# A change to a kernel

A Trainium2 kernel in raw Bass. Each change is traced through the code before it is run; then its result is given, and at the end why.

## The inputs

From the reference program:

~~~python
kernel_name = 'mk_seq_preln_d2_jaxref_r8_9b059a'
~~~

The reference program's inputs, by name, type and shape:

~~~text
L0_attn_x: bfloat16 [1, 2048, 256]
L0_attn_W_qkv: bfloat16 [256, 768]
L0_attn_b_qkv: bfloat16 [768]
L0_attn_W_out: bfloat16 [256, 256]
L0_attn_b_out: bfloat16 [256]
L0_ffn_router_w: float32 [2048, 256]
L0_ffn_router_b: float32 [2048]
L0_ffn_expert_w: float32 [8, 256, 256]
L0_ffn_expert_b: float32 [8, 256]
L1_attn_d_kv_w: float32 [64, 256]
L1_attn_d_kv_b: float32 [64]
L1_attn_u_k_w: float32 [2048, 64]
L1_attn_u_k_b: float32 [2048]
L1_attn_u_v_w: float32 [2048, 64]
L1_attn_u_v_b: float32 [2048]
L1_attn_d_q_w: float32 [64, 256]
L1_attn_d_q_b: float32 [64]
L1_attn_u_q_w: float32 [2048, 64]
L1_attn_u_q_b: float32 [2048]
L1_attn_qr_w: float32 [1024, 64]
L1_attn_qr_b: float32 [1024]
L1_attn_out_w: float32 [256, 2048]
L1_attn_out_b: float32 [256]
L1_ffn_SU_ug: float32 [256]
L1_ffn_SU_dp: float32 [1024]
L1_ffn_Wscale_ug: float32 [2048]
L1_ffn_Wscale_dp: float32 [256]
L1_ffn_W_up: float32 [1024, 256]
L1_ffn_W_gate: float32 [1024, 256]
L1_ffn_W_down: float32 [256, 1024]
~~~

## The kernel

This version passes the check below. Parts that the changes do not touch are left out, as marked.

~~~python
# ... lines 1 to 8 stand in the diff
AX_X = mybir.AxisListType.X
P = 128
BANK = 512
EPS = 1e-5
MASKED = -1e30
class Chain:
    def __init__(self, sem):
        self.sem, self.n = sem, 0
    def next(self):
        self.n += 1
        return self.n
# ... lines 20 to 26 left out
def decoder_two_layers(nc, x_in, wq0, bq0, wk0, bk0, wv, bv, wout, bout, rwT, ewT, eb3, c_pick,
# ... lines 28 to 30 left out
    T, D = x_in.shape[1], x_in.shape[2]
    NT, KD, NB = T // P, D // P, T // BANK
    NH, HD = 16, 16
    E, O = 8, D
    EO = E * O
    C, DH = 64, 128
    INTER = wupT.shape[1]
    NI = INTER // P
    pe, dve, act, pool, sp = nc.tensor, nc.vector, nc.scalar, nc.gpsimd, nc.sync
    top = ExitStack()
    def sb(ctx, name, shape, dt=F32):
# ... lines 42 to 52 stand in the diff
    identb = sb(top, "identb", [P, P], BF16)
    x2 = sb(top, "x2", [P, NT, D])
    stats = sb(top, "stats", [P, NT, 6])
    mv = sb(top, "mv", [P, NT, 2])
    rstd = sb(top, "rstd", [P, NT])
    pmax = sb(top, "pmax", [P, 4])
    nmax = sb(top, "nmax", [P, 2])
    den = sb(top, "den", [P, 2, 4])
    rden = sb(top, "rden", [P, 2])
    def norm_vector(x, h, var_ready, root_ready, rows_ready):
# ... lines 63 to 65 left out
        dve.wait_ge(dve_step.sem, dve_step.next())
# ... lines 67 to 83 left out
    def turn_tensor(h, idn, dt, rows_ready, turned, by_vector, by_scalar):
        per = 4 if dt == F32 else 8
        groups = turn_jobs(per)
        for g, group in enumerate(groups):
            bank = psT[g % 2][:, :] if dt == F32 else psTb[g % 2]
# ... lines 89 to 96 left out
    def turn_vector(hT, dt, turned, by_vector):
        per = 4 if dt == F32 else 8
        for g, group in enumerate(turn_jobs(per)):
            bank = psT[g % 2][:, :] if dt == F32 else psTb[g % 2]
# ... lines 101 to 104 left out
    def turn_scalar(hT, dt, turned, by_scalar):
        per = 4 if dt == F32 else 8
        for g, group in enumerate(turn_jobs(per)):
            bank = psT[g % 2][:, :] if dt == F32 else psTb[g % 2]
# ... lines 109 to 119 left out
        L = ExitStack()
# ... lines 121 to 143 left out
        N = ExitStack()
# ... lines 145 to 153 left out
        half = (slice(0, 64), slice(64, P))
        loaded, loaded_moe = sem("a_loaded"), sem("a_loaded_moe")
        var_ready, root_ready, rows_ready = sem("a_var"), sem("a_root"), sem("a_rows")
        turned, by_vector, by_scalar = sem("a_turned"), sem("a_byv"), sem("a_bys")
# ... lines 158 to 162 left out
        row_max, shift_turned, shift_taken = sem("a_row_max"), sem("a_shift_turned"), sem("a_shift_taken")
        q_copied, shifted = sem("a_q_copied"), sem("a_shifted")
        score_ready, exp_done = sem("a_score_ready"), sem("a_exp_done")
        pv_done, pv_taken, normed = sem("a_pv_done"), sem("a_pv_taken"), sem("a_normed")
        ct_ready, ct_taken = sem("a_ct_ready"), sem("a_ct_taken")
        out_ready, out_taken = sem("a_out_ready"), sem("a_out_taken")
# ... lines 169 to 499 left out
        def sync():
            sp.dma_start(ident[:, :], c_ident).then_inc(loaded, 16)
            sp.dma_start(x1[:, :, :], x_in[0].rearrange("(t p) d -> p t d", p=P)).then_inc(loaded, 16)
            sp.dma_start(maskf[:, :], c_mask).then_inc(loaded, 16)
            sp.dma_start(rf[:, :, :], rwT.rearrange("(k p) n -> p k n", p=P)).then_inc(loaded_moe, 16)
            sp.dma_start(ef[:, :, :], ewT.rearrange("(k p) n -> p k n", p=P)).then_inc(loaded_moe, 16)
            sp.dma_start(bf[:, :], eb3).then_inc(loaded_moe, 16)
            sp.dma_start(pick[:, :, :], c_pick).then_inc(loaded_moe, 16)
# ... lines 508 to 515 left out
    def mixture():
        L = ExitStack()
# ... lines 518 to 530 left out
        turned, by_vector, by_scalar = sem("m_turned"), sem("m_byv"), sem("m_bys")
# ... lines 532 to 622 left out
        def scalar():
# ... lines 624 to 644 left out
            def scale_experts(t):
# ... lines 646 to 648 left out
                for e in range(E // 2, E):
                    bank = (psO, psP)[e // 2 - 2]
                    act.wait_ge(expert_ready, 4 * t + e // 2 + 1)
                    act.activation(scaled[:, e - E // 2, :], bank[:, (e % 2) * O:(e % 2 + 1) * O], ACT.Copy,
                                   scale=csum[:, t % 2, e:e + 1]).then_inc(scaled_ready, 1)
# ... lines 654 to 663 left out
        def gpsimd():
# ... lines 665 to 675 left out
            def add_scaled(t):
                pool.wait_ge(mixed, t + 1)
                pool.wait_ge(above, 2 * min(t + 2, NT))
                for e in range(E // 2):
# ... lines 680 to 682 left out
                    pool.tensor_tensor(x2[:, t, :], x2[:, t, :], scaled[:, e, :], ALU.add).then_inc(added, 1)
# ... lines 684 to 688 left out
        vector()
        scalar()
        tensor()
        gpsimd()
# ... lines 693 to 712 stand in the diff
            outw_s = sb(N, "outw_s", [P, NH, D])
            uv_s = sb(N, "uv_s", [P, NH, C])
            buv_s = sb(N, "buv_s", [P, NH])
            outb_s = sb(N, "outb_s", [P, D])
            blat_s = sb(N, "blat_s", [P, 1])
            dlat_s = sb(N, "dlat_s", [P, KD, P])
            uq_s = sb(N, "uq_s", [P, NH, C])
            uk_s = sb(N, "uk_s", [P, NH, C])
            bq_s = sb(N, "bq_s", [P, NH])
            qr_s = [sb(N, f"qr_s{r}", [P, NH, C]) for r in range(2)]
# ... lines 723 to 728 stand in the diff
            lat_ready, lat_split = sem("l_lat_ready"), sem("l_lat_split")
            kv_ready, kv_taken = sem("l_kv_ready"), sem("l_kv_taken")
            bt_ready, bt_by_vector, bt_by_scalar = sem("l_bt_ready"), sem("l_bt_v"), sem("l_bt_a")
            buv_ready, fold_ready, fold_taken, beta_ready = (sem("l_buv"), sem("l_fold"), sem("l_fold_taken"), sem("l_beta"))
            FIRST, MORE = 6 * 16, 13 * 16
            def sync():
                sp.dma_start(dlat_s[:, :, :], dlatT.rearrange("(k p) n -> p k n", p=P)).then_inc(loaded_first, 16)
                sp.dma_start(blat_s[:, :], blat).then_inc(loaded_first, 16)
                sp.dma_start(uq_s[:, :, :], uq.rearrange("(h p) n -> p h n", p=P)).then_inc(loaded_more, 16)
                sp.dma_start(uk_s[:, :, :], uk.rearrange("(h p) n -> p h n", p=P)).then_inc(loaded_more, 16)
                sp.dma_start(bq_s[:, :], bq).then_inc(loaded_more, 16)
                for r, src in enumerate((qr1T, qr2T)):
                    for rows in (rotary, latent):
# ... lines 742 to 748 stand in the diff
                sp.dma_start(uv_s[:, :, :], uv.rearrange("(h p) n -> p h n", p=P)).then_inc(loaded_first, 16)
                sp.dma_start(buv_s[:, :], buv).then_inc(loaded_first, 16)
                sp.dma_start(outb_s[:, :], outb.partition_broadcast(P)).then_inc(loaded_first, 16)
            def tensor():
                pe.wait_ge(loaded_first, FIRST)
                turn_tensor(hC, ident[:, :], F32, rows_ready, turned, by_vector, by_scalar)
                for j in range(NB):
                    for k in range(KD):
# ... lines 757 to 768 stand in the diff
                    if h >= 2:
                        pe.wait_ge(taken, h // 2)
                    pe.matmul(bank[0:C, 0:D], uv_s[:, h, :], outw_s[:, h, :], start=True, stop=True).then_inc(bt_ready, 1)
                for h in range(NH):
                    ins = pe.matmul(psP[:, 0:D], buv_s[:, h:h + 1].broadcast_to([P, P]), outw_s[:, h, :],
                                    start=(h == 0), stop=(h == NH - 1))
                ins.then_inc(buv_ready, 1)
                pe.wait_ge(loaded_more, MORE)
                pe.wait_ge(bt_by_vector, NH // 2)
                pe.wait_ge(bt_by_scalar, NH // 2)
                pe.wait_ge(kv_taken, NT // 4)
# ... lines 780 to 785 left out
                for h in range(NH):
                    ins = pe.matmul(psP[0:C, h:h + 1], uk_s[:, h, :], bq_s[:, h:h + 1], start=True, stop=True)
                ins.then_inc(beta_ready, 1)
            def vector():
# ... lines 790 to 814 stand in the diff
                dve.wait_ge(dve_step.sem, dve_step.next())
                for t in range(NT):
                    ins = dve.tensor_tensor(x2[:, t, :], x2[:, t, :], outb_s[:, :], ALU.add)
                ins.then_inc(dve_step.sem, 1)
# ... lines 819 to 830 stand in the diff
                    dve.wait_ge(fold_ready, g + 1)
                    heads = slice(8 * g, 8 * g + 8)
                    src = psT[g][0:C, :].rearrange("p (h c) -> p h c", c=C)
                    dve.tensor_copy(fold_hi[:, heads, :], src).then_inc(dve_step.sem, 1)
                    dve.wait_ge(dve_step.sem, dve_step.next())
                    dve.tensor_tensor(fold_lo[:, heads, :], src, fold_hi[:, heads, :].bitcast(F32),
# ... lines 837 to 855 stand in the diff
            tensor()
# ... lines 857 to 882 stand in the diff
            i = n % NT
            return i - 1 if 1 <= i <= 12 and n // NT + 1 < NH else None
        def rotated_by(head, p):
# ... lines 886 to 905 stand in the diff
                    pe.wait_ge(rotated, rotated_by(head, piece))
                pe.wait_ge(weights_in, 11 * (head + 1))
                if kind < 2:
                    pe.matmul(psP[:, :], wr_lo[kind][:, :], lat_hi[:, cols], start=True, stop=False)
                    pe.matmul(psP[:, :], wr_hi[kind][:, :], lat_lo[:, cols], start=False, stop=False)
                    pe.matmul(psP[:, :], wr_hi[kind][:, :], lat_hi[:, cols], start=False, stop=True).then_inc(piece_ready, 1)
                else:
                    fl2, fh2 = (w[:, :, :].rearrange("p a n -> p (a n)") for w in (fl, fh))
# ... lines 914 to 948 stand in the diff
                    return
                pe.wait_ge(ctx_taken, n + 1)
# ... lines 951 to 985 stand in the diff
            ins.then_inc(filled, 1)
            def rotate(head, piece):
                j, kind = divmod(piece, 3)
                cols = slice(j * BANK, (j + 1) * BANK)
                dve.wait_ge(piece_ready, 12 * head + piece + 1)
                if head or j:
                    dve.wait_ge(joined, 28 * head + 7 * (j - 1) + 6)
                dve.scalar_tensor_tensor(out=rot[kind][:, :], in0=psP[:, :], scalar=br[kind][:, head:head + 1],
                                         in1=trig[:, kind, cols], op0=ALU.add, op1=ALU.mult).then_inc(rotated, 1)
# ... lines 995 to 1026 stand in the diff
            for piece in range(12):
                if piece % 3 < 2:
# ... lines 1029 to 1082 stand in the diff
                act.wait_ge(out_ready, n + 1)
                act.wait_ge(inverted, n + 1)
                if n:
                    act.wait_ge(out_added, n)
# ... lines 1087 to 1108 stand in the diff
                done = 11 * head
                for r in range(2):
                    for w, src in ((wr_hi[r], qr_hi[r]), (wr_lo[r], qr_lo[r])):
                        for rows in (rotary, latent):
                            pool.tensor_copy(w[rows, rows], src[rows, head, :]).then_inc(weights_in, 1)
                            done += 1
                            pool.wait_ge(weights_in, done)
                for w, src in ((fh, fold_hi), (fl, fold_lo)):
                    pool.tensor_copy(w[:, :, :], src[:, head:head + 1, :].broadcast_to([C, 2, C])).then_inc(weights_in, 1)
                    done += 1
# ... lines 1119 to 1134 stand in the diff
                            pool.wait_ge(joined, done)
                        pool.tensor_tensor(lo, whole[rotary, :], hi.bitcast(F32), ALU.subtract).then_inc(joined, 1)
                        done += 1
# ... lines 1138 to 1148 stand in the diff
                pool.wait_ge(out_taken, n + 1)
                pool.tensor_tensor(x2[:, n % NT, :], x2[:, n % NT, :], part[:, :], ALU.add).then_inc(out_added, 1)
                pool.wait_ge(out_added, n + 1)
            pool.wait_ge(filled, 1)
# ... lines 1153 to 1170 stand in the diff
        hD = sb(L, "hD", [P, NT, D])
        hDT = [sb(L, f"hDT{q}", [P, KD, T], F32R) for q in range(2)]
        had = sb(L, "had", [P, 2, P])
        wug = sb(L, "wug", [P, 2, KD, INTER])
        wdn = sb(L, "wdn", [P, NI, D])
# ... lines 1176 to 1188 left out
        butterflied, turned, h_high, h_low = sem("f_butterfly"), sem("f_turned"), sem("f_h_high"), sem("f_h_low")
        down_ready, down_taken = sem("f_down_ready"), sem("f_down_taken")
        gate_ready, silu_done, inner_done = sem("f_gate"), sem("f_silu"), sem("f_inner")
        out_ready, out_added = sem("f_out"), sem("f_out_added")
# ... lines 1193 to 1197 left out
        def sync():
            sp.dma_start(had[:, :, :], c_had.rearrange("s p n -> p s n")).then_inc(loaded, 16)
            for u, w in enumerate((wupT, wgateT)):
                sp.dma_start(wug[:, u, :, :], w.rearrange("(k p) n -> p k n", p=P)).then_inc(loaded, 16)
            sp.dma_start(wdn[:, :, :], wdownT.rearrange("(k p) n -> p k n", p=P)).then_inc(loaded, 16)
            sp.dma_start(su1[:, :], su_ug).then_inc(loaded, 16)
            sp.dma_start(su2[:, :], su_dp).then_inc(loaded, 16)
            sp.dma_start(wsc[:, :, :], ws_ug).then_inc(loaded, 16)
            sp.dma_start(wsd[:, :], ws_dp.partition_broadcast(P)).then_inc(loaded, 16)
            for t in range(NT):
                sp.wait_ge(out_added, t + 1)
                sp.dma_start(out[0, t * P:(t + 1) * P, :], ot[:, t % 2, :]).then_inc(stored[t % 2], 16)
            sp.wait_ge(stored[0], 16 * (NT // 2))
            sp.wait_ge(stored[1], 16 * (NT // 2))
        def tensor():
            pe.wait_ge(loaded, LOADS)
            n = 0
            for u in range(2):
                for k in range(KD):
                    for c in range(INTER // BANK):
                        bank = psS[:, (n % 4) * BANK:(n % 4 + 1) * BANK]
# ... lines 1219 to 1303 left out
        def scalar():
# ... lines 1305 to 1319 left out
            for c in range(NB):
                for m in range(NI):
# ... lines 1322 to 1325 left out
                    act.activation(sg[:, b, :], psS[:, (2 * b + 1) * BANK:(2 * b + 2) * BANK], ACT.Silu,
                                   scale=wsc[:, 1, m:m + 1]).then_inc(silu_done, 1)
        def gpsimd():
            pool.wait_ge(loaded, LOADS)
            src, dst, done = wdn, wdnH, 0
            for h in halvings:
# ... lines 1332 to 1337 left out
                src, dst = dst, src
# ... lines 1339 to 1342 left out
        gpsimd()
        L.close()
    first_attention()
    mixture()
# ... lines 1347 to 1352 stand in the diff
    import concourse.bacc as bacc
    from concourse.bass_utils import run_bass_kernel_spmd as run
    a = {k: np.asarray(v) for k, v in inputs.items()}
    T, D = a["L0_attn_x"].shape[1:]
    NH, HD, C, DH, E = 16, 16, 64, 128, 8
# ... lines 1358 to 1361 left out
    for name, w, b1 in (("q", W[:, 0:D], b[0:D]), ("k", W[:, D:2 * D], b[D:2 * D])):
        cols = np.zeros((D, NH // 2, 2, 64), w.dtype)
        cols[..., 0:HD] = w.reshape(D, NH // 2, 2, HD)
        rows = np.zeros((NH // 2, 2, 64), w.dtype)
# ... lines 1366 to 1423 left out
~~~

## The check

Each version is built for the chip and then run in the instruction-level simulator with its race detector on. The run must end, and the outputs must be finite and agree with the reference within bounds. A version can fail by a data race, a semaphore race, a deadlock, NaN or inf, wrong values, a read of memory that it has not written, or a refusal by the build. The simulator fills memory that was never written with NaN and refuses most reads of bytes that still belong to an earlier tile. The race detector takes semaphore waits and drains, with what follows from them, as order. Queue order serves between TensorE's matmuls and transposes, except in the row-tile case below; on another engine it does not order a compute instruction's write after an earlier compute instruction's read, whatever the distance. It also counts as data races, when nothing orders them, two engines on one PSUM bank and 32-partition quadrant, reads included; two matmuls from different row tiles of one tiling mode into one bank and quadrant; and two Pool instructions in which different Q7 cores both read or both write the same 16 partitions, the cores being counted from each operand's start partition. A wait on an engine's compute instruction covers its earlier compute instructions. Most reads of SBUF or PSUM bytes last written under another tensor's name are refused, padding included.

## Change 1, to the kernel above

~~~diff
--- before.py
+++ after.py
@@ -1,8 +1,10 @@
 from contextlib import ExitStack
 import concourse.bass as bass
+import numpy as np
 from concourse import mybir
 F32 = mybir.dt.float32
 BF16 = mybir.dt.bfloat16
+F16 = mybir.dt.float16
 F32R = mybir.dt.float32r
 ACT = mybir.ActivationFunctionType
 ALU = mybir.AluOpType
@@ -42,11 +44,12 @@
         return ctx.enter_context(nc.sbuf_tensor(name, shape, dt))
     def sem(name):
         return top.enter_context(nc.semaphore(name))
-    psS = top.enter_context(nc.psum_tensor("psS", [P, 4 * BANK], F32))
-    psT = [top.enter_context(nc.psum_tensor(f"psT{i}", [P, BANK], F32)) for i in range(2)]
-    psO = top.enter_context(nc.psum_tensor("psO", [P, BANK], F32))
-    psP = top.enter_context(nc.psum_tensor("psP", [P, BANK], F32))
-    psTb = [t[:, :].bitcast(BF16) for t in psT]
+    def eight_banks(ctx, use):
+        single = [ctx.enter_context(nc.psum_tensor(f"{n}{use}", [P, w * BANK], F32))
+                  for n, w in (("psS", 4), ("psT", 1), ("psU", 1), ("psO", 1), ("psP", 1))]
+        return single[0], single[1:3], single[3], single[4], [t[:, :].bitcast(BF16) for t in single[1:3]]
+    eight = ExitStack()
+    psS, psT, psO, psP, psTb = eight_banks(eight, 0)
     dve_step = Chain(sem("dve_step"))
     pool_step = Chain(sem("pool_step"))
     ident = sb(top, "ident", [P, P])
@@ -693,20 +696,22 @@
         nc.all_engine_barrier()
         L.close()
     def second_attention():
+        nonlocal psS, psT, psO, psP, psTb, eight
         L = ExitStack()
-        SLOTS = NH + 1
         SCALE = float(DH + C) ** -0.5
+        LIFT = 14.0
+        KV_TOP = 1024.0
         latent, rotary = slice(C, 2 * C), slice(0, C)
         lat_hi = sb(L, "lat_hi", [P, T], F32R)
         lat_lo = sb(L, "lat_lo", [P, T], F32R)
-        kv_both = sb(L, "kv_both", [P, NT, 2 * C], F32R)
-        BT = sb(L, "BT", [P, SLOTS, D])
-        fold_hi = sb(L, "fold_hi", [C, SLOTS, C], F32R)
-        fold_lo = sb(L, "fold_lo", [C, SLOTS, C], F32R)
-        beta = sb(L, "beta", [P, SLOTS])
-        qr_hi = [sb(L, f"qr_hi{r}", [P, SLOTS, C], F32R) for r in range(2)]
-        qr_lo = [sb(L, f"qr_lo{r}", [P, SLOTS, C], F32R) for r in range(2)]
-        br = [sb(L, f"br{r}", [P, SLOTS]) for r in range(2)]
+        kv16 = sb(L, "kv16", [P, NT, 2 * C], F16)
+        BT = sb(L, "BT", [P, NH, D])
+        fold_hi = sb(L, "fold_hi", [C, NH, C], F32R)
+        fold_lo = sb(L, "fold_lo", [C, NH, C], F32R)
+        beta = sb(L, "beta", [P, NH])
+        qr_hi = [sb(L, f"qr_hi{r}", [P, NH, C], F32R) for r in range(2)]
+        qr_lo = [sb(L, f"qr_lo{r}", [P, NH, C], F32R) for r in range(2)]
+        br = [sb(L, f"br{r}", [P, NH]) for r in range(2)]
         trig = sb(L, "trig", [P, 2, T])
         def fold_weights():
             N = ExitStack()
@@ -723,6 +728,9 @@
             hC = sb(N, "hC", [P, NT, D])
             hCT = sb(N, "hCT", [P, KD, T])
             latf = sb(N, "latf", [P, T])
+            lats = sb(N, "lats", [P, T])
+            top_kv = sb(N, "top_kv", [P, 2])
+            kv_unit = sb(N, "kv_unit", [P, 2])
             loaded_first, loaded_more = sem("l_first"), sem("l_more")
             var_ready, root_ready, rows_ready = sem("l_var"), sem("l_root"), sem("l_rows")
             turned, by_vector, by_scalar = sem("l_turned"), sem("l_byv"), sem("l_bys")
@@ -742,7 +750,7 @@
                         sp.dma_start(qr_s[r][rows, :, :], src).then_inc(loaded_more, 16)
                 for r, src in enumerate((br1, br2)):
                     for rows in (rotary, latent):
-                        sp.dma_start(br[r][rows, 0:NH], src).then_inc(loaded_more, 16)
+                        sp.dma_start(br[r][rows, :], src).then_inc(loaded_more, 16)
                 for rows in (rotary, latent):
                     sp.dma_start(trig[rows, :, :], c_trig.rearrange("r p n -> p r n")).then_inc(loaded_more, 16)
                 sp.dma_start(outw_s[:, :, :], outwT.rearrange("(h p) n -> p h n", p=P)).then_inc(loaded_first, 16)
@@ -757,12 +765,12 @@
                         ins = pe.matmul(psS[:, j * BANK:(j + 1) * BANK], dlat_s[:, k, :], hCT[:, k, j * BANK:(j + 1) * BANK],
                                         start=(k == 0), stop=(k == KD - 1))
                 ins.then_inc(lat_ready, 1)
-                pe.wait_ge(lat_split, 1)
+                pe.wait_ge(lat_split, 2)
                 for g in range(NT // 4):
                     if g:
                         pe.wait_ge(kv_taken, g)
                     for m in range(4):
-                        ins = pe.transpose(psT[0][:, m * P:(m + 1) * P], latf[:, (4 * g + m) * P:(4 * g + m + 1) * P], ident[:, :])
+                        ins = pe.transpose(psT[0][:, m * P:(m + 1) * P], lats[:, (4 * g + m) * P:(4 * g + m + 1) * P], ident[:, :])
                     ins.then_inc(kv_ready, 1)
                 for h in range(NH):
                     bank, taken = ((psO, bt_by_vector), (psT[1], bt_by_scalar))[h % 2]
@@ -790,25 +798,35 @@
                 norm_vector(x2, hC, var_ready, root_ready, rows_ready)
                 dve.wait_ge(loaded_first, FIRST)
                 turn_vector(hCT, F32, turned, by_vector)
+                dve.memset(lats[rotary, :], 0.0)
                 dve.wait_ge(lat_ready, 1)
                 dve.tensor_scalar(latf[:, :], psS[:, :], blat_s[:, 0:1], None, ALU.add).then_inc(dve_step.sem, 1)
                 dve.wait_ge(dve_step.sem, dve_step.next())
+                dve.tensor_reduce(top_kv[latent, 0:1], latf[latent, :], AX_X, ALU.max, apply_absolute_value=True).then_inc(dve_step.sem, 1)
                 dve.tensor_copy(lat_hi[:, :], latf[:, :]).then_inc(dve_step.sem, 1)
-                dve.wait_ge(dve_step.sem, dve_step.next())
+                dve_step.next()
+                dve.wait_ge(dve_step.sem, dve_step.next())
+                dve.tensor_scalar(kv_unit[latent, 0:1], top_kv[latent, 0:1], 1e-30, 1.0 / KV_TOP, ALU.max, ALU.mult).then_inc(dve_step.sem, 1)
+                dve.wait_ge(dve_step.sem, dve_step.next())
+                dve.tensor_copy(kv_unit[rotary, 0:1], kv_unit[latent, 0:1])
+                dve.reciprocal(kv_unit[latent, 1:2], kv_unit[latent, 0:1]).then_inc(dve_step.sem, 1)
+                dve.wait_ge(dve_step.sem, dve_step.next())
+                dve.tensor_scalar(lats[latent, :], latf[latent, :], kv_unit[latent, 1:2], None, ALU.mult).then_inc(lat_split, 1)
                 dve.tensor_tensor(lat_lo[:, :], latf[:, :], lat_hi[:, :].bitcast(F32), ALU.subtract).then_inc(lat_split, 1)
-                dve.wait_ge(lat_split, 1)
                 for g in range(NT // 4):
                     dve.wait_ge(kv_ready, g + 1)
                     kv = psT[0][:, :].rearrange("p (m c) -> p m c", c=P)[:, :, C:2 * C]
-                    dve.tensor_copy(kv_both[:, 4 * g:4 * g + 4, 0:C], kv).then_inc(dve_step.sem, 1)
+                    dve.tensor_copy(kv16[:, 4 * g:4 * g + 4, 0:C], kv).then_inc(dve_step.sem, 1)
                     dve.wait_ge(dve_step.sem, dve_step.next())
-                    dve.tensor_tensor(kv_both[:, 4 * g:4 * g + 4, C:2 * C], kv,
-                                      kv_both[:, 4 * g:4 * g + 4, 0:C].bitcast(F32), ALU.subtract).then_inc(kv_taken, 1)
+                    dve.tensor_tensor(kv16[:, 4 * g:4 * g + 4, C:2 * C], kv, kv16[:, 4 * g:4 * g + 4, 0:C],
+                                      ALU.subtract).then_inc(kv_taken, 1)
                 for h in range(0, NH, 2):
                     dve.wait_ge(bt_ready, h + 1)
-                    dve.tensor_copy(BT[0:C, h + 1, :], psO[0:C, 0:D])
-                    dve.tensor_copy(BT[C:2 * C, h + 1, :], psO[0:C, 0:D]).then_inc(bt_by_vector, 1)
-                dve.memset(BT[:, 0, :], 0.0).then_inc(dve_step.sem, 1)
+                    dve.tensor_copy(BT[0:C, h, :], psO[0:C, 0:D])
+                    dve.tensor_copy(BT[C:2 * C, h, :], psO[0:C, 0:D]).then_inc(bt_by_vector, 1)
+                dve.wait_ge(bt_by_vector, NH // 2)
+                dve.wait_ge(bt_by_scalar, NH // 2)
+                dve.tensor_scalar(BT[:, :, :], BT[:, :, :], kv_unit[:, 0:1], None, ALU.mult).then_inc(dve_step.sem, 1)
                 dve.wait_ge(dve_step.sem, dve_step.next())
                 dve.wait_ge(buv_ready, 1)
                 dve.tensor_tensor(outb_s[:, :], psP[:, 0:D], outb_s[:, :], ALU.add).then_inc(dve_step.sem, 1)
@@ -819,12 +837,12 @@
                 dve.wait_ge(dve_step.sem, dve_step.next())
                 dve.wait_ge(loaded_more, MORE)
                 for r in range(2):
-                    dve.tensor_scalar(qr_s[r][rotary, :, :], qr_s[r][rotary, :, :], SCALE, None, ALU.mult)
-                    dve.tensor_scalar(br[r][rotary, 0:NH], br[r][rotary, 0:NH], SCALE, None, ALU.mult).then_inc(dve_step.sem, 1)
+                    dve.tensor_scalar(qr_s[r][rotary, :, :], qr_s[r][rotary, :, :], -SCALE, None, ALU.mult)
+                    dve.tensor_scalar(br[r][rotary, :], br[r][rotary, :], -SCALE, None, ALU.mult).then_inc(dve_step.sem, 1)
                     dve.wait_ge(dve_step.sem, dve_step.next())
-                    dve.tensor_copy(qr_hi[r][:, 0:NH, :], qr_s[r][:, :, :]).then_inc(dve_step.sem, 1)
+                    dve.tensor_copy(qr_hi[r][:, :, :], qr_s[r][:, :, :]).then_inc(dve_step.sem, 1)
                     dve.wait_ge(dve_step.sem, dve_step.next())
-                    dve.tensor_tensor(qr_lo[r][:, 0:NH, :], qr_s[r][:, :, :], qr_hi[r][:, 0:NH, :].bitcast(F32),
+                    dve.tensor_tensor(qr_lo[r][:, :, :], qr_s[r][:, :, :], qr_hi[r][:, :, :].bitcast(F32),
                                       ALU.subtract).then_inc(dve_step.sem, 1)
                     dve.wait_ge(dve_step.sem, dve_step.next())
                 for g in range(2):
@@ -837,19 +855,15 @@
                                       ALU.subtract).then_inc(fold_taken, 1)
                     dve.wait_ge(fold_taken, g + 1)
                 dve.wait_ge(beta_ready, 1)
-                dve.memset(beta[:, :], 0.0).then_inc(dve_step.sem, 1)
-                dve.wait_ge(dve_step.sem, dve_step.next())
-                dve.tensor_copy(beta[latent, 0:NH], psP[0:C, 0:NH]).then_inc(dve_step.sem, 1)
-                dve.wait_ge(dve_step.sem, dve_step.next())
-                dve.tensor_scalar(beta[latent, 0:NH], beta[latent, 0:NH], SCALE, None, ALU.mult).then_inc(dve_step.sem, 1)
+                dve.tensor_scalar(beta[latent, :], psP[0:C, 0:NH], -SCALE, None, ALU.mult).then_inc(dve_step.sem, 1)
                 dve.wait_ge(dve_step.sem, dve_step.next())
             def scalar():
                 norm_scalar(var_ready, root_ready)
                 turn_scalar(hCT, F32, turned, by_scalar)
                 for h in range(1, NH, 2):
                     act.wait_ge(bt_ready, h + 1)
-                    act.copy(BT[0:C, h + 1, :], psT[1][0:C, 0:D])
-                    act.copy(BT[C:2 * C, h + 1, :], psT[1][0:C, 0:D]).then_inc(bt_by_scalar, 1)
+                    act.copy(BT[0:C, h, :], psT[1][0:C, 0:D])
+                    act.copy(BT[C:2 * C, h, :], psT[1][0:C, 0:D]).then_inc(bt_by_scalar, 1)
             sync()
             vector()
             scalar()
@@ -857,26 +871,46 @@
             nc.all_engine_barrier()
             N.close()
         fold_weights()
-        qk_hi = [sb(L, f"qk_hi{b}", [P, 2, T], F32R) for b in range(2)]
-        qk_lo = [sb(L, f"qk_lo{b}", [P, 2, T], F32R) for b in range(2)]
+        QS, RING = 6, 4
+        HB = 2 * BANK
+        BY_POOL = 256
+        eight.close()
+        banks = ExitStack()
+        psS = banks.enter_context(nc.psum_tensor("psS6", [P, 3, HB], F32))
+        psO = banks.enter_context(nc.psum_tensor("psOb", [P, BANK], F32))
+        psP = banks.enter_context(nc.psum_tensor("psPb", [P, BANK], F32))
+        k_hi = [sb(L, f"k_hi{b}", [P, T], F32R) for b in range(2)]
+        k_lo = [sb(L, f"k_lo{b}", [P, T], F32R) for b in range(2)]
+        q_hi = sb(L, "q_hi", [P, QS, BANK], F32R)
+        q_lo = sb(L, "q_lo", [P, QS, BANK], F32R)
         wr_hi = [sb(L, f"wr_hi{r}", [P, P], F32R) for r in range(2)]
         wr_lo = [sb(L, f"wr_lo{r}", [P, P], F32R) for r in range(2)]
         fh = sb(L, "fh", [C, 2, C], F32R)
         fl = sb(L, "fl", [C, 2, C], F32R)
         rot = [sb(L, f"rot{r}", [P, BANK]) for r in range(2)]
         whole = sb(L, "whole", [P, BANK])
-        prob = sb(L, "prob", [P, 2, T])
-        probT = sb(L, "probT", [P, NT, 2 * P], F32R)
+        prob = sb(L, "prob", [P, 2, HB])
+        parts = sb(L, "parts", [P, RING, 2, HB], F16)
+        partsT = sb(L, "partsT", [P, RING, 2, HB // P, P], F16)
         beta_h = sb(L, "beta_h", [P, 1])
         cT = sb(L, "cT", [P, P])
         part = sb(L, "part", [P, D])
+        lows = sb(L, "lows", [P, 2, 2])
+        shift = sb(L, "shift", [P, 2])
         filled, weights_in = sem("b_filled"), sem("b_weights")
         piece_ready, rotated, folded, joined = sem("b_piece"), sem("b_rotated"), sem("b_folded"), sem("b_joined")
-        score_ready, half_max, row_max, exp_done = sem("b_score"), sem("b_half_max"), sem("b_row_max"), sem("b_exp")
-        turned, high_done, low_done, pv_done = sem("b_turned"), sem("b_high"), sem("b_low"), sem("b_pv")
-        inverted, ctx_taken, out_ready, out_taken, out_added = (sem("b_inverted"), sem("b_ctx"), sem("b_out"),
-                                                                sem("b_out_taken"), sem("b_out_added"))
+        score_ready, half_min, shift_ready, exp_done = sem("b_score"), sem("b_half_min"), sem("b_shift"), sem("b_exp")
+        high_done, low_by_vector, low_by_pool = sem("b_high"), sem("b_low_v"), sem("b_low_p")
+        landed = [sem(f"b_landed{s}") for s in range(RING)]
+        pv_done, inverted, ctx_taken, out_ready, out_taken, out_added = (
+            sem("b_pv"), sem("b_inverted"), sem("b_ctx"), sem("b_out"), sem("b_out_taken"), sem("b_out_added"))
         TILES = NH * NT
+        def half_at(n, g):
+            return (2 * n + g) % RING
+        def turns(n, g):
+            return (2 * n + g) // RING + 1
+        def q_slot(head, j):
+            return (4 * head + j) % QS
         def pieces_before(n):
             return min(max(n % NT - 1, 0), 12)
         def piece_at(n):
@@ -886,20 +920,17 @@
             return 8 * head + 2 * (p // 3) + min(p % 3, 2)
         def folded_by(head, p):
             return 4 * head + p // 3
-        def joined_by(head, p):
-            return 28 * head + 7 * (p // 3) + (6 if p % 3 == 2 else 0)
-        def next_head(n):
-            return min(n // NT + 1, NH)
         def bank_free(n):
             if n // NT + 1 < NH:
-                return rotated_by(n // NT + 1, pieces_before(n)), folded_by(n // NT + 1, pieces_before(n))
+                p = min(max(n % NT, 0), 12)
+                return rotated_by(n // NT + 1, p), folded_by(n // NT + 1, p)
             return 8 * NH, 4 * NH
         def tensor():
             def project(head, piece):
                 j, kind = divmod(piece, 3)
                 cols = slice(j * BANK, (j + 1) * BANK)
-                if head and (head - 1) * NT + piece + 1 > 0:
-                    pe.wait_ge(out_taken, (head - 1) * NT + piece + 1)
+                if head and (head - 1) * NT + piece - 1 > 0:
+                    pe.wait_ge(out_taken, (head - 1) * NT + piece - 1)
                 if folded_by(head, piece):
                     pe.wait_ge(folded, folded_by(head, piece))
                 if rotated_by(head, piece):
@@ -914,35 +945,35 @@
                     pe.matmul(psP[:, :], fl2, lat_hi[0:C, cols], start=True, stop=False)
                     pe.matmul(psP[:, :], fh2, lat_lo[0:C, cols], start=False, stop=False)
                     pe.matmul(psP[:, :], fh2, lat_hi[0:C, cols], start=False, stop=True).then_inc(piece_ready, 1)
-            def scores(n, j):
+            def scores(n, g):
                 if n >= TILES:
                     return
-                b, i = (n // NT) % 2, n % NT
-                q, k = slice(i * P, (i + 1) * P), slice(j * BANK, (j + 1) * BANK)
-                bank = psS[:, j * BANK:(j + 1) * BANK]
-                if n:
-                    pe.wait_ge(exp_done, 2 * (n - 1) + j // 2 + 1)
-                if i == 0 and j == 0:
-                    pe.wait_ge(joined, 28 * (n // NT + 1))
-                pe.matmul(bank, qk_lo[b][:, 0, q], qk_hi[b][:, 1, k], start=True, stop=False)
-                pe.matmul(bank, qk_hi[b][:, 0, q], qk_lo[b][:, 1, k], start=False, stop=False)
-                pe.matmul(bank, qk_hi[b][:, 0, q], qk_hi[b][:, 1, k], start=False, stop=True).then_inc(score_ready, 1)
-            def turn(n, g):
-                pe.wait_ge(exp_done, 2 * n + g // 2 + 1)
-                if 4 * n + g >= 2:
-                    pe.wait_ge(low_done, 4 * n + g - 1)
-                for m in range(4):
-                    ins = pe.transpose(psT[g % 2][:, m * P:(m + 1) * P], prob[:, n % 2, (4 * g + m) * P:(4 * g + m + 1) * P],
-                                       ident[:, :])
-                ins.then_inc(turned, 1)
+                head, i = divmod(n, NT)
+                slot, b = q_slot(head, i // 4), head % 2
+                q = slice((i % 4) * P, (i % 4 + 1) * P)
+                if 2 * n + g >= 3:
+                    pe.wait_ge(exp_done, 2 * n + g - 2)
+                if i == 0 and g == 0:
+                    pe.wait_ge(joined, 28 * (head + 1))
+                for m in range(2):
+                    bank = psS[:, (2 * n + g) % 3, m * BANK:(m + 1) * BANK]
+                    k = slice((2 * g + m) * BANK, (2 * g + m + 1) * BANK)
+                    pe.matmul(bank, q_lo[:, slot, q], k_hi[b][:, k], start=True, stop=False)
+                    pe.matmul(bank, q_hi[:, slot, q], k_lo[b][:, k], start=False, stop=False)
+                    ins = pe.matmul(bank, q_hi[:, slot, q], k_hi[b][:, k], start=False, stop=True)
+                ins.then_inc(score_ready, 1)
             def context(n, g):
-                if n < 0:
+                if not 0 <= n < TILES:
                     return
-                pe.wait_ge(low_done, 4 * n + g + 1)
+                s = half_at(n, g)
+                pe.wait_ge(landed[s], 16 * turns(n, g))
                 if g == 0 and n:
                     pe.wait_ge(ctx_taken, n)
-                for m in range(4 * g, 4 * g + 4):
-                    ins = pe.matmul(psO[:, 0:2 * P], kv_both[:, m, :], probT[:, m, :], start=(m == 0), stop=(m == NT - 1))
+                for m in range(HB // P):
+                    for half in range(2):
+                        ins = pe.matmul(psO[:, 0:P], kv16[:, g * (HB // P) + m, :], partsT[:, s, half, m, :],
+                                        start=(g == 0 and m == 0 and half == 0),
+                                        stop=(g == 1 and m == HB // P - 1 and half == 1))
                 ins.then_inc(pv_done, 1)
             def output(n, at):
                 if n < 0:
@@ -951,35 +982,26 @@
                 rot_free, fold_free = bank_free(at)
                 pe.wait_ge(rotated, rot_free)
                 pe.wait_ge(folded, fold_free)
-                pe.matmul(psP[:, 0:D], cT[:, :], BT[:, n // NT + 1, :], start=True, stop=True).then_inc(out_ready, 1)
+                if n:
+                    pe.wait_ge(out_taken, n)
+                pe.matmul(psP[:, 0:D], cT[:, :], BT[:, n // NT, :], start=True, stop=True).then_inc(out_ready, 1)
             pe.wait_ge(filled, 1)
             for piece in range(12):
                 project(0, piece)
-            for j in range(NB):
-                scores(0, j)
-            for n in range(TILES):
+            scores(0, 0)
+            scores(0, 1)
+            for n in range(TILES + 2):
                 scores(n + 1, 0)
+                if n < TILES and piece_at(n) is not None:
+                    project(n // NT + 1, piece_at(n))
+                context(n - 2, 1)
                 scores(n + 1, 1)
-                turn(n, 0)
-                context(n - 1, 2)
-                context(n - 1, 3)
-                scores(n + 1, 2)
-                scores(n + 1, 3)
-                output(n - 1, n)
-                turn(n, 1)
-                turn(n, 2)
-                if piece_at(n) is not None:
-                    project(n // NT + 1, piece_at(n))
-                context(n, 0)
-                context(n, 1)
-                turn(n, 3)
-            context(TILES - 1, 2)
-            context(TILES - 1, 3)
-            output(TILES - 1, TILES - 1)
+                output(n - 2, min(n, TILES - 1))
+                context(n - 1, 0)
         def vector():
             for b in range(2):
-                dve.tensor_copy(qk_hi[b][latent, 1, :], lat_hi[latent, :].bitcast(F32))
-                dve.tensor_copy(qk_lo[b][latent, 1, :], lat_lo[latent, :].bitcast(F32)).then_inc(dve_step.sem, 1)
+                dve.tensor_copy(k_hi[b][latent, :], lat_hi[latent, :].bitcast(F32))
+                dve.tensor_copy(k_lo[b][latent, :], lat_lo[latent, :].bitcast(F32)).then_inc(dve_step.sem, 1)
                 dve.wait_ge(dve_step.sem, dve_step.next())
             for w in (*wr_hi, *wr_lo):
                 ins = dve.tensor_scalar(w[:, :], ident[:, :], 0.0, None, ALU.mult)
@@ -995,32 +1017,39 @@
             def half(n, g):
                 if n >= TILES:
                     return
-                dve.wait_ge(score_ready, 4 * n + 2 * g + 2)
-                dve.tensor_reduce(pmax[:, g:g + 1], psS[:, g * 2 * BANK:(g + 1) * 2 * BANK], AX_X, ALU.max).then_inc(half_max, 1)
-            def whole_max(n):
+                dve.wait_ge(score_ready, 2 * n + g + 1)
+                if g == 0 and n >= 2:
+                    dve.wait_ge(shift_ready, n - 1)
+                dve.tensor_reduce(lows[:, n % 2, g:g + 1], psS[:, (2 * n + g) % 3, :], AX_X, ALU.min).then_inc(half_min, 1)
+            def whole_min(n):
                 if n >= TILES:
                     return
-                dve.wait_ge(half_max, 2 * n + 2)
-                if n:
-                    dve.wait_ge(exp_done, 2 * n)
-                dve.tensor_reduce(nmax[:, n % 2:n % 2 + 1], pmax[:, 0:2], AX_X, ALU.max, negate=True).then_inc(row_max, 1)
+                dve.wait_ge(half_min, 2 * n + 2)
+                if n >= 2:
+                    dve.wait_ge(exp_done, 2 * n - 2)
+                dve.tensor_scalar(shift[:, n % 2:n % 2 + 1], lows[:, n % 2, 0:1], lows[:, n % 2, 1:2],
+                                  LIFT * float(np.log(2.0)), ALU.min, ALU.add).then_inc(shift_ready, 1)
             def low(n, g):
-                if n < 0:
+                if n >= TILES:
                     return
-                dve.wait_ge(high_done, 4 * n + g + 1)
-                src = psT[g % 2][:, :].rearrange("p (m q) -> p m q", q=P)
-                dve.tensor_tensor(probT[:, 4 * g:4 * g + 4, P:2 * P], src,
-                                  probT[:, 4 * g:4 * g + 4, 0:P].bitcast(F32), ALU.subtract).then_inc(low_done, 1)
+                s = half_at(n, g)
+                dve.wait_ge(high_done, 2 * n + g + 1)
+                dve.tensor_tensor(parts[:, s, 1, BY_POOL:HB], prob[:, g, BY_POOL:HB], parts[:, s, 0, BY_POOL:HB],
+                                  ALU.subtract).then_inc(low_by_vector, 1)
             def take_context(n):
-                if n < 0:
+                if not 0 <= n < TILES:
                     return
-                dve.wait_ge(pv_done, 4 * n + 4)
+                dve.wait_ge(pv_done, 2 * n + 2)
                 if n:
                     dve.wait_ge(out_ready, n)
-                dve.tensor_reduce(cT[:, :], psO[:, 0:2 * P].rearrange("p (s q) -> p q s", s=2), AX_X, ALU.add).then_inc(ctx_taken, 1)
+                dve.tensor_copy(cT[:, :], psO[:, 0:P]).then_inc(ctx_taken, 1)
             def invert(n):
+                if n >= TILES:
+                    return
                 p = n % 2
                 dve.wait_ge(exp_done, 2 * n + 2)
+                if n >= 2:
+                    dve.wait_ge(out_taken, n - 1)
                 dve.reduce_sum(den[:, p, 2:3], den[:, p, 0:2], AX_X).then_inc(dve_step.sem, 1)
                 dve.wait_ge(dve_step.sem, dve_step.next())
                 dve.reciprocal(rden[:, p:p + 1], den[:, p, 2:3]).then_inc(inverted, 1)
@@ -1029,54 +1058,52 @@
                     rotate(0, piece)
             half(0, 0)
             half(0, 1)
-            whole_max(0)
-            for n in range(TILES):
-                low(n - 1, 2)
-                low(n - 1, 3)
+            whole_min(0)
+            for n in range(TILES + 2):
                 half(n + 1, 0)
-                take_context(n - 1)
                 low(n, 0)
+                if n < TILES and piece_at(n) is not None and piece_at(n) % 3 < 2:
+                    rotate(n // NT + 1, piece_at(n))
+                take_context(n - 2)
                 half(n + 1, 1)
-                whole_max(n + 1)
+                whole_min(n + 1)
                 low(n, 1)
-                if piece_at(n) is not None and piece_at(n) % 3 < 2:
-                    rotate(n // NT + 1, piece_at(n))
-                invert(n)
-            low(TILES - 1, 2)
-            low(TILES - 1, 3)
-            take_context(TILES - 1)
+                invert(n - 1) if n else None
             dve.wait_ge(out_added, TILES)
         def scalar():
-            def fold(head, piece, scores_so_far):
+            def fold(head, piece, halves_scored):
                 j = piece // 3
-                cols = slice(j * BANK, (j + 1) * BANK)
+                slot = q_slot(head, j)
                 act.wait_ge(piece_ready, 12 * head + piece + 1)
                 if head or j:
                     act.wait_ge(joined, 28 * head + 7 * j)
                 act.wait_ge(weights_in, 11 * (head + 1))
-                act.activation(whole[latent, :], psP[latent, :], ACT.Identity, bias=beta_h[latent, 0:1], scale=SCALE)
-                if scores_so_far:
-                    act.wait_ge(score_ready, scores_so_far)
-                act.activation(qk_hi[head % 2][latent, 0, cols], psP[latent, :], ACT.Identity, bias=beta_h[latent, 0:1],
-                               scale=SCALE).then_inc(folded, 1)
-            def exponentials(n, g):
+                act.activation(whole[latent, :], psP[latent, :], ACT.Identity, bias=beta_h[latent, 0:1], scale=-SCALE)
+                if halves_scored:
+                    act.wait_ge(score_ready, halves_scored)
+                act.activation(q_hi[latent, slot, :], psP[latent, :], ACT.Identity, bias=beta_h[latent, 0:1],
+                               scale=-SCALE).then_inc(folded, 1)
+            def exponential(n, g):
                 if n >= TILES:
                     return
                 p = n % 2
                 if g == 0:
-                    act.wait_ge(row_max, n + 1)
+                    act.wait_ge(shift_ready, n + 1)
                     if n >= 2:
-                        act.wait_ge(turned, 4 * (n - 1))
                         act.wait_ge(inverted, n - 1)
-                cols = slice(g * 2 * BANK, (g + 1) * 2 * BANK)
-                act.activation(prob[:, p, cols], psS[:, cols], ACT.Exp, bias=nmax[:, p:p + 1], scale=1.0,
+                if n:
+                    act.wait_ge(low_by_vector, 2 * (n - 1) + g + 1)
+                    act.wait_ge(low_by_pool, 2 * (n - 1) + g + 1)
+                act.activation(prob[:, g, :], psS[:, (2 * n + g) % 3, :], ACT.Exp, bias=shift[:, p:p + 1], scale=-1.0,
                                accum_out=den[:, p, g:g + 1]).then_inc(exp_done, 1)
             def high(n, g):
-                act.wait_ge(turned, 4 * n + g + 1)
-                if n:
-                    act.wait_ge(pv_done, 4 * (n - 1) + g + 1)
-                act.copy(probT[:, 4 * g:4 * g + 4, 0:P],
-                         psT[g % 2][:, :].rearrange("p (m q) -> p m q", q=P)).then_inc(high_done, 1)
+                if n >= TILES:
+                    return
+                s = half_at(n, g)
+                act.wait_ge(exp_done, 2 * n + g + 1)
+                if turns(n, g) > 1:
+                    act.wait_ge(landed[s], 16 * (turns(n, g) - 1))
+                act.copy(parts[:, s, 0, :], prob[:, g, :]).then_inc(high_done, 1)
             def normalise(n):
                 if n < 0:
                     return
@@ -1087,22 +1114,16 @@
                 act.activation(part[:, :], psP[:, 0:D], ACT.Copy, scale=rden[:, n % 2:n % 2 + 1]).then_inc(out_taken, 1)
             for piece in range(2, 12, 3):
                 fold(0, piece, 0)
-            exponentials(0, 0)
-            exponentials(0, 1)
-            for n in range(TILES):
+            for n in range(TILES + 2):
+                exponential(n, 0)
                 high(n, 0)
-                normalise(n - 1)
+                if n < TILES and piece_at(n) is not None and piece_at(n) % 3 == 2:
+                    fold(n // NT + 1, piece_at(n), 2 * (n + 1))
+                exponential(n, 1)
                 high(n, 1)
-                exponentials(n + 1, 0)
-                high(n, 2)
-                if piece_at(n) is not None and piece_at(n) % 3 == 2:
-                    fold(n // NT + 1, piece_at(n), 4 * min(n + 2, TILES))
-                high(n, 3)
-                exponentials(n + 1, 1)
-            normalise(TILES - 1)
+                normalise(n - 2)
         def gpsimd():
             def take_weights(head):
-                flat = lambda a: a.rearrange("p a n -> p (a n)")
                 if head:
                     pool.wait_ge(piece_ready, 12 * head)
                     pool.wait_ge(folded, 4 * head)
@@ -1119,16 +1140,16 @@
                     pool.wait_ge(weights_in, done)
                 pool.tensor_copy(beta_h[:, :], beta[:, head:head + 1]).then_inc(weights_in, 1)
                 pool.wait_ge(weights_in, done + 1)
-            def join(head, piece, scores_so_far):
+            def join(head, piece, halves_scored):
                 j, kind = divmod(piece, 3)
-                cols, b = slice(j * BANK, (j + 1) * BANK), head % 2
+                cols, b, slot = slice(j * BANK, (j + 1) * BANK), head % 2, q_slot(head, j)
                 done = 28 * head + 7 * j
                 if kind == 1:
                     pool.wait_ge(rotated, 8 * head + 2 * j + 2)
-                    if scores_so_far:
-                        pool.wait_ge(score_ready, scores_so_far)
-                    for m, rows in enumerate((rotary, latent)):
-                        hi, lo = qk_hi[b][rotary, m, cols], qk_lo[b][rotary, m, cols]
+                    if halves_scored:
+                        pool.wait_ge(score_ready, halves_scored)
+                    for rows, hi, lo in ((rotary, q_hi[rotary, slot, :], q_lo[rotary, slot, :]),
+                                         (latent, k_hi[b][rotary, cols], k_lo[b][rotary, cols])):
                         for dst in (hi, whole[rotary, :]):
                             pool.tensor_tensor(dst, rot[0][rows, :], rot[1][rows, :], ALU.add).then_inc(joined, 1)
                             done += 1
@@ -1138,11 +1159,18 @@
                         pool.wait_ge(joined, done)
                 elif kind == 2:
                     pool.wait_ge(folded, 4 * head + j + 1)
-                    if scores_so_far:
-                        pool.wait_ge(score_ready, scores_so_far)
-                    pool.tensor_tensor(qk_lo[b][latent, 0, cols], whole[latent, :],
-                                       qk_hi[b][latent, 0, cols].bitcast(F32), ALU.subtract).then_inc(joined, 1)
+                    if halves_scored:
+                        pool.wait_ge(score_ready, halves_scored)
+                    pool.tensor_tensor(q_lo[latent, slot, :], whole[latent, :], q_hi[latent, slot, :].bitcast(F32),
+                                       ALU.subtract).then_inc(joined, 1)
                     pool.wait_ge(joined, done + 7)
+            def low(n, g):
+                if n >= TILES:
+                    return
+                s = half_at(n, g)
+                pool.wait_ge(high_done, 2 * n + g + 1)
+                pool.tensor_tensor(parts[:, s, 1, 0:BY_POOL], prob[:, g, 0:BY_POOL], parts[:, s, 0, 0:BY_POOL],
+                                   ALU.subtract).then_inc(low_by_pool, 1)
             def add(n):
                 if n < 0:
                     return
@@ -1153,18 +1181,34 @@
             take_weights(0)
             for piece in range(12):
                 join(0, piece, 0)
-            for n in range(TILES):
-                add(n - 1)
-                if piece_at(n) is not None:
-                    join(n // NT + 1, piece_at(n), 4 * min(n + 2, TILES))
-                if n % NT == 0 and n // NT + 1 < NH:
+            for n in range(TILES + 2):
+                low(n, 0)
+                add(n - 3)
+                low(n, 1)
+                if n < TILES and piece_at(n) is not None:
+                    join(n // NT + 1, piece_at(n), 2 * (n + 1))
+                if n < TILES and n % NT == 0 and n // NT + 1 < NH:
                     take_weights(n // NT + 1)
             add(TILES - 1)
+        def sync():
+            for n in range(TILES):
+                for g in range(2):
+                    s = half_at(n, g)
+                    sp.wait_ge(low_by_vector, 2 * n + g + 1)
+                    sp.wait_ge(low_by_pool, 2 * n + g + 1)
+                    if turns(n, g) > 1:
+                        sp.wait_ge(pv_done, 2 * n + g + 1 - RING)
+                    sp.dma_start_transpose(partsT[:, s, :, :, :].rearrange("p a m q -> p (a m) q"),
+                                           parts[:, s, :, :].rearrange("p a k -> p (a k)")).then_inc(landed[s], 16)
         vector()
         scalar()
         tensor()
         gpsimd()
+        sync()
         nc.all_engine_barrier()
+        banks.close()
+        eight = ExitStack()
+        psS, psT, psO, psP, psTb = eight_banks(eight, 1)
         L.close()
     def gated():
         L = ExitStack()
@@ -1347,6 +1391,7 @@
     first_layer.close()
     second_attention()
     gated()
+    eight.close()
     top.close()
 def kernel(**inputs):
     import numpy as np
~~~

### Trace

**Step 1, hunks in order.**
- Imports add numpy and F16.
- PSUM tensors move into `eight_banks`, which makes 8 banks under suffixed names.
- Tables shrink from SLOTS to NH. `kv_both` becomes F16 `kv16`. LIFT and KV_TOP are added.
- `lats`, `top_kv` and `kv_unit` are added in fold_weights. `br` loads take the whole width.
- PE waits `lat_split` 2 and transposes `lats`.
- DVE computes a scale per latent row. BT is indexed by h and scaled by `kv_unit`.
- SCALE becomes -SCALE. The two memset/copy steps of `beta` become a single write to `beta[latent, :]`.
- The main phase gets 6+1+1 banks, k_hi/k_lo, a q ring of 6, `parts`/`partsT` rings of 4, and new semaphores.
- PE transposes become `dma_start_transpose` on SP. The loops run TILES + 2 trips.
- The banks are closed and eight reopened. `eight.close()` is added at the end.

**Step 2, PSUM totals.** Eight banks: 4+1+1+1+1 = 8. After `eight.close()` come psS6 at 3*1024 fp32 = 6 banks, then psOb and psPb, 8 in all. `banks.close()` precedes the second `eight_banks(eight, 1)`. `nonlocal` rebinds the names that the helper closures read. Every new bank is written by a matmul before it is read.

**Step 3, latent scaling.** Is each new byte written before it is read? `latf` is waited for. The reduce writes `top_kv[latent, 0:1]` and the copy writes lat_hi. Two increments meet one bare `next()` and one waited `next()`, so the count agrees. `kv_unit[latent, 0:1]` is waited for. `kv_unit[rotary, 0:1]` is copied from it before the reciprocal, whose increment is waited on and covers the copy. `lats[rotary, :]` is memset and `lats[latent, :]` is written before `lat_split` reaches 2, so PE reads 128 written partitions. Column 1 of kv_unit on rotary rows is never read. The deleted wait on `lat_split` loses nothing, since PE waits for 2 before `kv_ready`.

**Step 4, BT.** Even h is written by DVE and odd h by ACT. DVE waits `bt_by_vector` 8 and `bt_by_scalar` 8 before the in-place scaling, so all 16 slots are written. Rows 0:C meet the hi context and rows C:2C the lo context, both scaled by the unit of the same latent index. The arithmetic holds.

**Step 5, beta.** The old code ran `dve.memset(beta[:, :], 0.0)` and then filled `beta[latent, 0:NH]`. The new code has only `dve.tensor_scalar(beta[latent, :], psP[0:C, 0:NH], -SCALE, None, ALU.mult)`. `latent` is `slice(C, 2 * C)`, partitions 64 to 127. Who writes `beta[0:64, :]`? The sync loads name dlat, blat, uq, uk, bq, qr, br, trig, outw, uv, buv and outb. The vector body is fully printed and has no other write to beta. Scalar writes BT, and its helpers are passed other tensors. In the main phase `vector()` begins with k_hi, k_lo and the wr tables, and nothing writes beta. The PE cannot write SBUF, so the omitted PE lines do not matter.

Is it read? `take_weights(head)` still has `pool.tensor_copy(beta_h[:, :], beta[:, head:head + 1])`, with `beta_h` at [P, 1]. At head 0 it reads partitions 0 to 127 of column 0. Partitions 0 to 63 were never written under the name `beta`. If a first-layer tensor covered those bytes, they were last written under another name; otherwise they are fresh NaN. Both are faulty reads. The uses of beta_h take only `beta_h[latent, 0:1]`, so the result would not be poisoned, but the read itself happens.

**Step 6, when it happens.** `pool.wait_ge(filled, 1)` is met by the fill of the tables, then `take_weights(0)` runs eight copies of wr blocks, two fold copies and the beta copy, the eleventh. Its operands qr_hi, qr_lo and fold are written on all the rows that are read. The first attention head cannot start without `weights_in` 11, so this read comes before any score on every schedule.

**Step 7, range and signs.** q is negated, so psS holds minus the score. The min plus 14 ln 2 gives probabilities up to 2^14, below the F16 limit. kv is at most 1024. The den sum carries the same 2^14, which divides out.

**Step 8, score ring.** Half h = 2n+g uses slot h % 3. PE waits `exp_done` h-2, which is the exponential of h-3. For h=3 that is 1. The DVE reduce of h-3 precedes it through `shift_ready`. `shift` for n waits `exp_done` 2n-2, the finish of tile n-2. Both reuses are ordered.

**Step 9, parts ring.** Half 4 reuses slot 0. SP waits `pv_done` 1 before writing partsT, and ACT waits `landed[0]` 16 before writing parts. Each slot has its own semaphore and one DMA in flight, as the Trainium skill's DMA page asks. All transposes are issued from SP, one stream, with 2-byte data into SBUF and 128 partitions. PE waits 16 * turns. prob is reused after `low_by_vector` and `low_by_pool` of the previous tile.

**Step 10, psP and q ring.** Project at trip n waits `out_taken` n-2, and output(n-3) was the last one issued. Output at trip n waits for i pieces, those projected up to trip n. For head+1, j=3 (pieces 9 to 11, i=10 to 12) the slot held j=1 of the current head, tiles 4 to 7, and the wait 2(n+1) covers them.

**Step 11, end.** At n = TILES+1 (257) output takes 255, normalise takes 255, and add takes 254, followed by `add(TILES - 1)`. Each count reaches its last wait, so no deadlock shows.

**Step 12, weighing.** The rings, counts and ranges close. The SBUF growth in fold_weights is small: lats adds 8 KiB, while kv16 and the lost slots return about 6. The read of `beta[0:64, 0]` after the memset was removed is certain on every schedule and is met at the start of the main phase. The forecast is a refusal of a read of unwritten or foreign bytes.

Verdict before the run: it reads memory that it has not written, or goes out of bounds (chance of passing: 5 in 100).

### Result

The version read memory that it had not written, or went out of bounds.

~~~text
RuntimeError: Attempt to read data for sbuf tensor beta (id: 77) accessed memory that's potentially conflicting with
  - ew1 (line 44, 
~~~

## Trying a fix

Step 5 found this fault: the refused tensor `beta` is read on partitions 0 to 63 by the `beta_h` copy in `take_weights`, though only `beta[latent, :]` is written. The named `ew1` is the earlier owner of those bytes. A write of `beta[rotary, :]` supplies them.

~~~diff
--- before.py
+++ after.py
@@ -856,4 +856,5 @@
                     dve.wait_ge(fold_taken, g + 1)
                 dve.wait_ge(beta_ready, 1)
+                dve.memset(beta[rotary, :], 0.0)
                 dve.tensor_scalar(beta[latent, :], psP[0:C, 0:NH], -SCALE, None, ALU.mult).then_inc(dve_step.sem, 1)
                 dve.wait_ge(dve_step.sem, dve_step.next())
~~~

The memset fills rows 0 to 63 and the scaling fills rows 64 to 127, so all of `beta` is written before the barrier and before the Pool copy. The two writes touch disjoint partitions, and the increment on the second covers the first, so no count moves and no space is added. What remains is a second fault in the rewritten main phase, such as a ring reuse or a race, that the early stop hid. Chance of passing: 66 in 100.

The patched version failed with a data race.

~~~text
RaceCondition: Serialization hazard (Pool instruction with Q7 core 4 reading SBUF partitions 64-79 then Pool instruction with Q7 core 0 reading SBUF partitions 64-79): the earlier instruction is Pool instruction #276 and engine Pool is only synchronized with Pool instructions through #275 when the current instruction issues; two Q7 cores both reading, or both writing, the same 16 SBUF partitions at the same time can corrupt data and hang the Pool engine (seen on trn2 hardware). Make the Pool engine wait for the earlier instruction's completion before it issues the current one.
Earlier instruction:
I-38383 :  PL TensorTensor wait:S[b_high]>=8 out=[dt.float16@parts_set+7168:[[8192, 128], [1, 256]]] in=[dt.float32@prob_set+1024:[[2048, 128], [1, 256]], dt.float16@parts_set+6144:[[8192, 128], [1, 256]]] op=AluOpType.subtract  update:S[b_low_p]++1
Current instruction:
[cut]
~~~

### A second try, on top of the first

The run shows the first fault gone: the Pool stream has passed `take_weights(0)` and reached tile 3, so another fault that it hid now shows. The earlier instruction waits `b_high` 8 and updates `b_low_p`: `low(3, 1)`, on 128 partitions, where core 4 reads 64-79. The current one is cut, but core 0 reading 64-79 means an operand starting at 64. At n=3 the next work is `join` of piece 2, kind 2, which reads `whole[latent, :]` and `q_hi[latent, slot, :]`. Its waits, `folded` and `score_ready` 8, do not cover `low(3, 1)`. The change put `low` on Pool ahead of `join`. Pool must wait `low_by_pool` 2n+2, which is `halves_scored`. Kind 1 starts on `rotary`, core 0 on 0-15 as in `low`, and its wait on `joined` covers `low` before the latent reads; `take_weights` likewise starts on `rotary`.

~~~diff
--- before.py
+++ after.py
@@ -1162,4 +1162,5 @@
                     pool.wait_ge(folded, 4 * head + j + 1)
                     if halves_scored:
+                        pool.wait_ge(low_by_pool, halves_scored)
                         pool.wait_ge(score_ready, halves_scored)
                     pool.tensor_tensor(q_lo[latent, slot, :], whole[latent, :], q_hi[latent, slot, :].bitcast(F32),
~~~

At trip n Pool has issued 2n+2 `low` instructions before `join`, so the wait on `low_by_pool` is always met and covers the latest one. Later increments come after the wait in Pool's own order, so they cannot race with it, and no deadlock is added. The prologue passes 0 and skips the wait. The rings and counts of the later tiles have not yet run to the end, and a further race there is the main risk. Chance of passing: 73 in 100.

The patched version passed the check.

The pass confirms both patches together; the patched version was not run on a chip. The second message cut off its current instruction, so the kind 2 `join` was inferred from the code; with only the wait before it added, the hazard was gone. The added wait cures the Q7 race and gives up the overlap of `low(n, 1)` with the kind 2 `join`. The `memset` of `beta[rotary, :]` restores half of the deleted one and only quiets the check, since `fold` uses `beta_h[latent, 0:1]`. Copying `latent` rows alone in `take_weights` would likely serve.

## Why change 1 failed

The deciding rule is the stated check: most reads of SBUF or PSUM bytes last written under another tensor's name are refused, and this Pool copy is one of them. In the passing kernel the deleted full-height memset protected the same full-height copy.

A chip would not be harmed by this read. The code uses only `beta_h[latent, 0:1]` as the bias in `fold`, so the stale half is copied and never consumed. Only the checker objects (chip not run).

The second fault falls under another rule of the check: two Pool instructions in which different Q7 cores both read, or both write, the same 16 partitions need a wait or an explicit drain between them. The cores are counted from each operand's start partition, and program order on Pool does not hold them apart. The kernel before the change had no `low` on Pool. There each weight copy and each write of `join` was waited for on its own count, and `add` waited for `out_added`.

The trace in hindsight. The forecast was right, by the real cause. Step 5 decided it: one writer on partitions 64 to 127, one reader on 0 to 127. Step 6 placed it correctly as the eleventh weight copy (8 + 2 + 1). Both hold.

The result settles step 5's alternative between foreign bytes and fresh NaN: the message reports a conflict with another tensor, and the first name in its cut list is `ew1`. Steps 8 to 11 were not tested by the first run, but the patched version passed with their rings and counts unchanged.

One omission: step 9 followed `low_by_pool` to other engines but never checked Pool's `low` against the following `join` on Pool itself. The second run met that race, and the patched version has the wait. Step 5 handled the left-out lines by elimination, not by a guess.

To carry over. When a change drops a whole-tensor memset because later writes seem enough, list every remaining read of that tensor by partition range, including copies whose extra rows are never used, and compare it with the ranges still written. When it adds work to Pool, also compare the operands' start partitions with those of the Pool instructions before and after it.
